# A change to a kernel

A Trainium2 kernel in raw Bass. Each change is traced through the code before it is run; then its result is given, and at the end why.

## The inputs

From the reference program:

~~~python
kernel_name = 'mk_lm_tower_d1_tok_ids768_r4_78b94b'
~~~

The reference program's inputs, by name, type and shape:

~~~text
x: int32 [16, 128]
mask_BS_i1_0: int32 [16, 128]
L0_tok_word_emb: float32 [50257, 192]
L0_tok_pos_emb: float32 [512, 192]
L0_tok_type_emb: float32 [2, 192]
L0_tok_ln_gamma: float32 [192]
L0_tok_ln_beta: float32 [192]
L0_attn_w_qkv: float32 [576, 192]
L0_attn_w_proj: float32 [192, 192]
L0_attn_b_proj: float32 [192]
L0_ffn_Wsc: float32 [192, 4]
L0_ffn_bsc: float32 [4]
L0_ffn_W1c: float32 [4, 192, 768]
L0_ffn_b1c: float32 [4, 768]
L0_ffn_W2c: float32 [4, 768, 192]
L0_ffn_b2c: float32 [4, 192]
L0_ffn_Wsu: float32 [192, 4]
L0_ffn_bsu: float32 [4]
L0_ffn_W1u: float32 [4, 192, 768]
L0_ffn_b1u: float32 [4, 768]
L0_ffn_W2u: float32 [4, 768, 192]
L0_ffn_b2u: float32 [4, 192]
~~~

## The kernel

This version passes the check below. Parts that the changes do not touch are left out, as marked.

~~~python
from contextlib import ExitStack
import concourse.bass as bass
from concourse import mybir
F32 = mybir.dt.float32
F16 = mybir.dt.float16
BF16 = mybir.dt.bfloat16
I32 = mybir.dt.int32
ALU = mybir.AluOpType
ACT = mybir.ActivationFunctionType
AX = mybir.AxisListType.X
ds = bass.ds
P = 128
SEQS = 16
NT = SEQS
N = NT * P
D = 192
D2 = D - P
DX = 2 * P
HEADS = 12
HD = D // HEADS
RG = 4
CH = HEADS // RG
QC = CH * P
F = 768
FC = F // P
E = 4
CAP = N // E
HB = 6
TC = NT + E - 1
TU = (N - CAP) // P + E - 1
TT = TC + TU
EPS = 1e-5
XS = 2.0 ** 11
VS = 2.0 ** -3
UN = 1.0 / (XS * XS)
SCORE = HD ** -0.5
WE = 2 * F + FC * D
W1 = 3 * F
W2 = FC * D
LEVELS = 7
STEPS = 15
AHEAD = 4
GB = AHEAD + 2
YB = 3
def upto(engine, semaphore, count):
    if not isinstance(count, int) or count > 0:
        engine.wait_ge(semaphore, count)
def clip(count, most):
    return min(count, most) if isinstance(count, int) else count
def within(i, n):
    return not isinstance(i, int) or 0 <= i < n
def build(nc, ids, types, word, pos, type_emb, gamma, beta, wqkvp, b_proj,
          wr, br, wexp, b1, b2, xrows, out):
    with ExitStack() as ctx:
        def sb(name, shape, dt):
            return ctx.enter_context(nc.sbuf_tensor(name, shape, dt))
        def sem(name):
            return ctx.enter_context(nc.semaphore(name))
        ident = sb("ident", [P, P], F32)
        before = sb("before", [P, P], F16)
        ones = sb("ones", [P, P], F16)
        low_rows = sb("low_rows", [P, 1], F32)
        low_heads_i = sb("low_heads_i", [P, 1], I32)
        low_heads = sb("low_heads", [P, 1], F32)
        minus_half = sb("minus_half", [P, 1], F32)
        iota_s = sb("iota_s", [P, P], F32)
# ... lines 67 to 80 left out
        b2_sb = sb("b2_sb", [P, 2 * E, D], F32)
        AC = 2 * QC + D + D
        w_hi = sb("w_hi", [P, AC], F16)
        w_lo = sb("w_lo", [P, AC], F16)
        w_mix = sb("w_mix", [P, AC], F16)
        w_tmp = sb("w_tmp", [P, AC], F16)
        stage = sb("stage", [P, 2, WE], F32)
        e_w = sb("e_w", [P, 2 * E, W1], F16)
        e_2 = sb("e_2", [P, 2 * E, W2], F32)
        masked = sb("masked", [P, F], F16)
        w1 = sb("w1", [P, 2, W1], F16)
        we = sb("we", [P, 2, D], F32)
        hg = sb("hg", [P, D], F32)
# ... lines 94 to 107 left out
        t_lo = sb("t_lo", [P, 2 * DX], F16)
        warm = sb("warm", [1, 1], F32)
        q_sb = sb("q_sb", [P, 2, QC], F32)
        k_sb = sb("k_sb", [P, 2, QC], F32)
        v_sb = sb("v_sb", [P, 2, HEADS, 2 * HD], F32)
        o_t = sb("o_t", [P, QC], F32)
        rawmax = sb("rawmax", [P, RG, CH], F32)
        negmax = sb("negmax", [P, RG, CH], F32)
        probs = sb("probs", [P, RG, CH, P], F32)
        probs_t = sb("probs_t", [P, RG, CH, P], F32)
        rden = sb("rden", [P, HEADS, 1], F32)
        h2 = sb("h2", [P, 2, D], F32)
        xg = sb("xg", [P, GB, DX], F32)
# ... lines 121 to 138 left out
        pm_rec = sb("pm_rec", [P, R2], F32)
        scale = sb("scale", [P, R2], F32)
        pm_c = sb("pm_c", [P, NT], F32)
        keys = sb("keys", [P, NT, E], F32)
# ... lines 143 to 163 left out
        slot_lo = sb("slot_lo", [P, NT], I32)
        slot_hf = sb("slot_hf", [P, NT], F32)
        slot_lf = sb("slot_lf", [P, NT], F32)
        valid = sb("valid", [P, NT], F32)
        tokv = sb("tokv", [P, NT], F32)
        scv = sb("scv", [P, NT], F32)
        st = stage[:, :, :].rearrange("p a n -> p (a n)")
        oh_s = st[:, 0:N // 2].bitcast(F16).rearrange("p (t s) -> p t s", t=NT)
        at0 = N // 2 + 3 * F
        oh_t = st[:, at0:at0 + NT * TC].rearrange("p (i t) -> p i t", i=NT)
        oh_m = st[:, at0 + NT * TC:at0 + 2 * NT * TC].bitcast(F16).rearrange("p (i a t) -> p i a t", i=NT, a=2)
        inv = sb("inv", [P, 2, TC], F32)
        empty = sb("empty", [P, TC], F32)
# ... lines 177 to 180 left out
        slot_scale = sb("slot_scale", [P, TT], F32)
        act = st[:, N // 2:N // 2 + 2 * F].rearrange("p (a f) -> p a f", a=2)
        bank = ctx.enter_context(nc.psum_tensor("bank", [P, 8, 512], F32))
        V_BANK, X2_BANK, T_BANK, Q_BANK = 4, 5, 6, 7
        s_ids, s_emb, s_small, s_wqkv, s_biases, s_b2 = sem("s_ids"), sem("s_emb"), sem("s_small"), sem("s_wqkv"), sem("s_biases"), sem("s_b2")
        s_exp = [sem("s_exp0"), sem("s_exp1")]
        s_exp2 = sem("s_exp2")
        s_word = sem("s_word")
# ... lines 189 to 191 left out
        s_const, s_pconst, s_types, s_pt = sem("s_const"), sem("s_pconst"), sem("s_types"), sem("s_pt")
        s_dconst = sem("s_dconst")
        s_whi, s_wsplit, s_ehi, s_esplit = sem("s_whi"), sem("s_wsplit"), sem("s_ehi"), sem("s_esplit")
        s_warm = sem("s_warm")
        s_tsel, s_e0 = sem("s_tsel"), sem("s_e0")
# ... lines 197 to 201 left out
        s_hg, s_h, s_bias, s_xn = sem("s_hg"), sem("s_h"), sem("s_bias"), sem("s_xn")
        s_T, s_Thi, s_Tlo = sem("s_T"), sem("s_Thi"), sem("s_Tlo")
        s_Q, s_K, s_VY = sem("s_Q"), sem("s_K"), sem("s_VY")
        s_q, s_k = sem("s_q"), sem("s_k")
        s_v, s_h2 = sem("s_v"), sem("s_h2")
        s_S = [sem(f"s_S{r}") for r in range(RG)]
        s_max, s_nmax = sem("s_max"), sem("s_nmax")
        s_P = [sem(f"s_P{r}") for r in range(RG)]
        s_PT = [sem(f"s_PT{r}") for r in range(RG)]
        s_PTe = [sem(f"s_PTe{r}") for r in range(RG)]
        s_OT, s_OB = sem("s_OT"), sem("s_OB")
        s_O, s_rd, s_att = sem("s_O"), sem("s_rd"), sem("s_att")
        s_xn2 = sem("s_xn2")
# ... lines 215 to 225 left out
        s_Y, s_yb, s_y = sem("s_Y"), sem("s_yb"), sem("s_y")
        N_CONST = 9
        wide = lambda t: t.rearrange("p t d -> p (t d)")
        def steps(engine, body):
            for i in range(-3, NT + 4):
                body(i, i % 2)
        def has_piece(i):
            return within(i, 4 * E)
        def lookup(engine, found, first, n):
            got = nc.values_load_multi_w_load_instructions(
                experts[0:1, ds(first, n)], engines=[engine], min_val=0, max_val=2 * E - 1,
                skip_runtime_bounds_check_because="a count of E - 1 comparisons, plus 0 or E")[1]
            for m in range(n):
                found[first + m] = got[m]
        block = ctx.enter_context(nc.Block())
        @block.sync
        def _(sp):
            sp.dma_start(ids_sb[:, :], ids).then_inc(s_ids, 16)
            sp.dma_start(types_sb[:, :], types).then_inc(s_emb, 16)
            sp.dma_start(wide(ty[:, :, :]), type_emb.broadcast_to([P, 2 * D])).then_inc(s_emb, 16)
            sp.dma_start(pos_sb[:, :], pos).then_inc(s_emb, 16)
            sp.dma_start(st[:, 0:AC], wqkvp[0]).then_inc(s_wqkv, 16)
            sp.dma_start(st[:, AC:2 * AC], wqkvp[1]).then_inc(s_wqkv, 16)
            sp.dma_start(gamma_sb[:, :], gamma.broadcast_to([P, D])).then_inc(s_small, 16)
            sp.dma_start(beta_sb[:, :], beta.broadcast_to([P, D])).then_inc(s_small, 16)
            sp.dma_start(bproj_sb[:, :], b_proj.broadcast_to([P, D])).then_inc(s_small, 16)
            sp.wait_ge(s_word, 16)
            sp.dma_start(wr_sb[:, :, :], wr).then_inc(s_biases, 16)
            sp.dma_start(br_sb[:, :], br.broadcast_to([P, 2 * E])).then_inc(s_biases, 16)
            sp.dma_start(b1_sb[:, :, :], b1).then_inc(s_biases, 16)
            def load_expert(x):
                if x == 1:
                    sp.wait_ge(s_wsplit, 2)
                upto(sp, s_esplit, 2 * (x - 1))
                sp.dma_start(stage[:, 1 - x % 2, 0:2 * F], wexp[:, x * WE:x * WE + 2 * F]).then_inc(s_exp[x % 2], 16)
                sp.dma_start(e_2[:, x, :], wexp[:, x * WE + 2 * F:(x + 1) * WE]).then_inc(s_exp2, 16)
            sp.wait_ge(s_word, 16 * 2)
            load_expert(0)
            def body(i, par):
                if has_piece(i + 1) and par == 1 and i > 0:
                    load_expert((i + 1) // 2)
                if within(i - 2, NT):
                    b = i - 2
                    sp.wait_ge(s_h2, b + 1)
                    upto(sp, s_out0, 16 * b)
                    sp.dma_start(out[ds(b * P, P), :], h2[:, par, :]).then_inc(s_out0, 16)
                    sp.wait_ge(s_xn2, 2 * b + 2)
                    upto(sp, s_x, 16 * b)
                    sp.dma_start(xrows[ds(b * P, P), :], xn2[:, par, :]).then_inc(s_x, 16)
            steps(sp, body)
            sp.dma_start(wide(b2_sb[:, :, :]), b2.broadcast_to([P, 2 * E * D])).then_inc(s_b2, 16)
        @block.gpsimd
        def _(pool):
            pool.memset(minus_half[:, :], -0.5).then_inc(s_const, 1)
            pool.memset(ident[:, :], 0.0).then_inc(s_pconst, 1)
            pool.memset(ones[:, :], 1.0).then_inc(s_pconst, 1)
            pool.memset(low_rows[:, :], 0.0).then_inc(s_pconst, 1)
            pool.wait_ge(s_pconst, 3)
            pool.affine_select(out=ident[:, :], in_=ident[:, :], compare_op=ALU.not_equal, fill=1.0,
# ... lines 285 to 287 left out
            pool.wait_ge(s_const, 3)
            pool.memset(low_rows[P // 2:P, :], XS).then_inc(s_const, 1)
            pool.wait_ge(s_const, 4)
            pool.iota(low_heads_i[:, :], pattern=[[0, 1]], base=0, channel_multiplier=1).then_inc(s_const, 1)
            pool.wait_ge(s_emb, 16 * 3)
            pool.tensor_tensor(pos_sb[:, :], pos_sb[:, :], ty[:, 0, :], ALU.add).then_inc(s_pt, 1)
            pool.tensor_tensor(ty[:, 1, :], ty[:, 1, :], ty[:, 0, :], ALU.subtract).then_inc(s_pt, 1)
            pool.tensor_copy(types_f[:, :], types_sb[:, :]).then_inc(s_types, 1)
            pool.wait_ge(s_ids, 16)
# ... lines 297 to 299 left out
            def embed(j, par):
                pool.tensor_tensor(we[:, par, :], ty[:, 1, :], types_f[:, ds(j, 1)].broadcast_to([P, D]),
                                   ALU.mult).then_inc(s_tsel, 1)
                pool.wait_ge(s_tsel, j + 1)
                pool.tensor_tensor(we[:, par, :], we[:, par, :], pos_sb[:, :], ALU.add).then_inc(s_e0, 1)
                pool.wait_ge(s_e0, j + 1)
                pool.indirect_dma_start(
                    out=we[:, par, :], out_offset=None, in_=word,
                    in_offset=bass.IndirectOffsetOnAxis(ap=ids_sb[:, j:j + 1], axis=0),
                    compute_op=ALU.add).then_inc(s_word, 16)
            def rstd_of(n, count):
                pool.wait_ge(s_mv[n], count)
                pool.tensor_scalar(vare[:, n, :], mv[:, n, 1:2], EPS, None, ALU.add).then_inc(s_ve[n], 1)
                if n > 0:
                    pool.tensor_scalar(mneg[:, n, :], mv[:, n, 0:1], -1.0, None, ALU.mult).then_inc(s_mneg[n], 1)
                pool.wait_ge(s_ve[n], count)
                pool.tensor_tensor(rstd[:, n, :], vare[:, n, :], minus_half[:, :], ALU.pow).then_inc(s_rs[n], 1)
            def centred(to, source, n, count, done):
                pool.wait_ge(s_rs[n], count)
                pool.wait_ge(s_mneg[n], count)
                for lo, at in ((0, 0), (P, D)):
                    pool.tensor_scalar(to[:, at:at + D - lo], source[:, lo:], mneg[:, n, :], rstd[:, n, :],
                                       ALU.add, ALU.mult).then_inc(done, 1)
# ... lines 323 to 326 left out
            def body(i, par):
                j = i + 3
                if within(j, NT):
                    rstd_of(0, j + 1)
                    rstd_of(1, j + 1)
                    upto(pool, s_T, j - 1)
                    centred(xn[:, j % 2, :], h[:, j % HB, :], 1, j + 1, s_xn)
                    if within(j + 2, NT):
                        pool.wait_ge(s_hg, j + 1)
                        pool.wait_ge(s_word, 16 * (j + 2))
                        embed(j + 2, j % 2)
                if within(i - 2, NT):
                    rstd_of(2, i - 1)
                    upto(pool, s_X2, i - 3)
                    upto(pool, s_x, 16 * (i - 3))
                    centred(xn2[:, par, :], h2[:, par, :], 2, i - 1, s_xn2)
# ... lines 343 to 354 left out
            def gather(g):
                if g in (0, TC):
                    pool.wait_ge(s_route, 1 + (g == TC))
                upto(pool, s_XT, g - GB + 1)
                pool.indirect_dma_start(
                    out=xg[:, g % GB, :], out_offset=None, in_=xrows,
                    in_offset=bass.IndirectOffsetOnAxis(ap=idx_in[:, g:g + 1], axis=0)).then_inc(s_gather[g % GB], 16)
            def scatter(o):
                if o in (0, TC):
                    pool.wait_ge(s_route_out, 1 + (o == TC))
                if o == TC:
                    for n in range(YB):
                        pool.wait_ge(s_scatter[n], 16 * len(range(n, TC, YB)))
                pool.wait_ge(s_y, o + 1)
                pool.indirect_dma_start(
                    out=out, out_offset=bass.IndirectOffsetOnAxis(ap=idx_out[:, o:o + 1], axis=0),
                    in_=y[:, o % YB, :], in_offset=None, bounds_check=N - 1, oob_is_err=False,
                    compute_op=ALU.add).then_inc(s_scatter[o % YB], 16)
            for g in range(AHEAD):
# ... lines 374 to 382 left out
        def _(act_e):
            act_e.wait_ge(s_wqkv, 32)
            act_e.wait_ge(s_const, 5)
            act_e.activation(w_hi[:, :], st[:, 0:AC], ACT.Copy, scale=XS).then_inc(s_whi, 1)
            act_e.activation(w_tmp[:, :], st[:, AC:2 * AC], ACT.Copy, scale=low_rows[:, :]).then_inc(s_whi, 1)
            act_e.activation(warm[:, :], ident[0:1, 0:1], ACT.Exp).then_inc(s_warm, 1)
            act_e.wait_ge(s_warm, 1)
            act_e.wait_ge(s_dconst, 1)
            def body(i, par):
                def exps(r):
                    if within(i, NT):
                        act_e.wait_ge(s_nmax, 2 * i + r // 2 + 1)
                        upto(act_e, s_PT[r], i)
                        for c in range(CH):
                            ins = act_e.activation(probs[:, r, c, :], bank[:, r, c * P:(c + 1) * P], ACT.Exp,
                                                   bias=negmax[:, r, c:c + 1], scale=SCORE)
                        ins.then_inc(s_P[r], 1)
                def evac_pt(r):
                    if within(i, NT):
                        act_e.wait_ge(s_PT[r], i + 1)
                        upto(act_e, s_O, i)
                        act_e.activation(probs_t[:, r, :, :].rearrange("p c k -> p (c k)"),
                                         bank[:, r, 0:QC], ACT.Copy).then_inc(s_PTe[r], 1)
                if within(i - 1, NT):
                    act_e.wait_ge(s_O, i)
                    upto(act_e, s_OB, i - 1)
                    act_e.activation(o_t[:, :], bank[:, Q_BANK, 0:QC], ACT.Copy).then_inc(s_OT, 1)
                if within(i - 4, NT):
                    act_e.wait_ge(s_X2, i - 3)
                    upto(act_e, s_VY, i + 1)
                    act_e.activation(x2t[:, :, :].rearrange("p a t -> p (a t)"), bank[:, X2_BANK, 0:DX],
                                     ACT.Copy).then_inc(s_x2t, 1)
                if has_piece(i):
                    x = i // 2
                    act_e.wait_ge(s_exp[x % 2], 16 * (x // 2 + 1))
                    if par == 0:
                        act_e.activation(e_w[:, x, 0:F], stage[:, 1 - x % 2, 0:F], ACT.Copy, scale=XS).then_inc(s_ehi, 1)
                    else:
                        upto(act_e, s_esplit, i - 1)
                        act_e.activation(masked[:, :], stage[:, 1 - x % 2, F:2 * F], ACT.Copy,
                                         scale=low_rows[:, :]).then_inc(s_ehi, 1)
                exps(0)
                exps(1)
                if within(i + 1, NT):
                    act_e.wait_ge(s_K, i + 2)
                    upto(act_e, s_S[RG - 1], i)
                    act_e.activation(k_sb[:, 1 - par, :], bank[:, T_BANK, 0:QC], ACT.Copy,
                                     scale=UN).then_inc(s_k, 1)
                exps(2)
                if within(i + 1, NT):
                    act_e.wait_ge(s_Q, i + 2)
                    act_e.activation(q_sb[:, 1 - par, :], bank[:, Q_BANK, 0:QC], ACT.Copy,
                                     scale=low_heads[:, :]).then_inc(s_q, 1)
                evac_pt(0)
                exps(3)
                evac_pt(1)
                evac_pt(2)
                if within(i + 2, NT + 3):
                    act_e.wait_ge(s_T, i + 3)
                    upto(act_e, s_VY, i + 2)
                    lo, hi = (0 if within(i + 2, NT) else DX), (2 * DX if within(i - 1, NT) else DX)
                    act_e.activation(t_hi[:, lo:hi], bank[:, T_BANK, lo:hi], ACT.Copy, scale=XS).then_inc(s_Thi, 1)
                evac_pt(3)
            steps(act_e, body)
# ... lines 447 to 450 left out
            def rows_hi(t):
                act_e.wait_ge(s_XT, t + 1)
                upto(act_e, s_H[1], t - 1)
                act_e.activation(xg_hi[:, t % 2, :], bank[:, 4, 0:DX], ACT.Copy,
                                 scale=XS).then_inc(s_xhi, 1)
            found = {}
            act_e.wait_ge(s_route, 1)
            lookup(mybir.EngineType.Activation, found, 0, TC)
            rows_hi(0)
            for t in range(TT):
                par = t % 2
                if t == TC - 1:
                    act_e.wait_ge(s_route, 2)
                    lookup(mybir.EngineType.Activation, found, TC, TU)
                if t + 1 < TT:
                    rows_hi(t + 1)
                upto(act_e, s_Y, t - 1)
                for half in range(2):
                    act_e.wait_ge(s_H[half], t + 1)
                    for f in range(half * 3, half * 3 + 3):
                        ins = act_e.activation(
                            act[:, par, f * P:(f + 1) * P],
                            bank[:, 2 * par + half, (f % 3) * P:(f % 3 + 1) * P],
                            ACT.Gelu, bias=b1_sb[:, ds(found[t], 1), f:f + 1].rearrange("p a b -> p (a b)"),
                            scale=UN)
                    ins.then_inc(s_g[half], 1)
        @block.vector
        def _(dve):
            stt = dve.scalar_tensor_tensor
            dve.wait_ge(s_const, 5)
            dve.tensor_scalar(low_heads_i[:, :], low_heads_i[:, :], HD, None, ALU.bitwise_and).then_inc(s_r, 1)
            dve.wait_ge(s_r, 1)
            dve.memset(v_sb[:, :, :, HD:], 1.0).then_inc(s_v, 1)
            dve.wait_ge(s_v, 1)
            dve.tensor_scalar(low_heads[:, :], low_heads_i[:, :], UN / HD, None, ALU.mult).then_inc(s_dconst, 1)
            dve.wait_ge(s_whi, 1)
            stt(out=w_lo[:, :], in0=st[:, 0:AC], scalar=XS, in1=w_hi[:, :], op0=ALU.mult,
                op1=ALU.subtract).then_inc(s_wsplit, 1)
            dve.wait_ge(s_whi, 2)
            stt(out=w_mix[:, :], in0=st[:, AC:2 * AC], scalar=XS, in1=w_tmp[:, :], op0=ALU.mult,
                op1=ALU.subtract).then_inc(s_wsplit, 1)
            def bn_stats(n, source, ready, count):
                dve.wait_ge(ready, count)
                dve.bn_stats(out=stats[:, n, :], in_=source).then_inc(s_st[n], 1)
            def bn_aggr(n, count, used, used_count):
                upto(dve, used, used_count)
                dve.wait_ge(s_st[n], count)
                dve.bn_aggr(out=mv[:, n, :], in_=stats[:, n, :]).then_inc(s_mv[n], 1)
            def body(i, par):
                j, k = i + 3, i + 1
                def maxima(r):
                    if within(i, NT):
                        dve.wait_ge(s_S[r], i + 1)
                        dve.tensor_reduce(rawmax[:, r, :], bank[:, r, 0:QC].rearrange("p (c k) -> p c k", c=CH),
                                          AX, ALU.max, negate=True).then_inc(s_max, 1)
                def scaled(r0, r1):
                    if within(i, NT):
                        dve.wait_ge(s_max, RG * i + r1)
                        upto(dve, s_P[r1 - 1], i)
                        dve.tensor_scalar(negmax[:, r0:r1, :], rawmax[:, r0:r1, :], SCORE, None,
                                          ALU.mult).then_inc(s_nmax, 1)
                if within(j, NT):
                    dve.wait_ge(s_mv[0], j + 1)
                    upto(dve, s_h, j)
                    stt(out=hg[:, :], in0=we[:, j % 2, :], scalar=mv[:, 0, 0:1], in1=gamma_sb[:, :],
                        op0=ALU.subtract, op1=ALU.mult).then_inc(s_hg, 1)
                maxima(0)
                maxima(1)
                if within(i - 1, NT):
                    dve.wait_ge(s_OB, i)
                    o = bank[:, X2_BANK, 0:QC].rearrange("p (h e) -> p h e", h=HEADS)
                    dve.reciprocal(rden[:, :, :], o[:, :, HD:HD + 1]).then_inc(s_rd, 1)
                scaled(0, 2)
                if within(i - 1, NT):
                    dve.wait_ge(s_rd, i)
                    dve.wait_ge(s_T, i + 2)
                    for h0, at in ((0, 0), (P // HD, D)):
                        n = HEADS - h0
                        dve.tensor_tensor(att[:, at:at + n * HD].rearrange("p (h e) -> p h e", h=n),
                                          o[:, h0:HEADS, 0:HD], rden[:, h0:HEADS, :].broadcast_to([P, n, HD]),
                                          ALU.mult).then_inc(s_att, 1)
                maxima(2)
                maxima(3)
                if within(j, NT):
                    dve.wait_ge(s_rs[0], j + 1)
                    dve.wait_ge(s_hg, j + 1)
                    upto(dve, s_xn, 2 * (j - HB + 1))
                    stt(out=h[:, j % HB, :], in0=hg[:, :], scalar=rstd[:, 0, :], in1=beta_sb[:, :],
                        op0=ALU.mult, op1=ALU.add).then_inc(s_h, 1)
                scaled(2, RG)
                if within(j, NT):
                    bn_stats(1, h[:, j % HB, :], s_h, j + 1)
                if within(j, NT):
                    bn_aggr(1, j + 1, s_xn, 2 * j)
                if within(k, NT + 5):
                    dve.wait_ge(s_VY, i + 2)
                if within(k, NT):
                    upto(dve, s_O, i)
                    dve.tensor_scalar(v_sb[:, 1 - par, :, 0:HD],
                                      bank[:, V_BANK, 0:D].rearrange("p (h e) -> p h e", h=HEADS),
                                      UN * VS, None, ALU.mult).then_inc(s_v, 1)
                if within(i - 2, NT):
                    upto(dve, s_out0, 16 * (i - 3))
                    upto(dve, s_xn2, 2 * (i - 3))
                    stt(out=h2[:, par, :], in0=bank[:, V_BANK, D:2 * D], scalar=UN / VS,
                        in1=h[:, (i - 2) % HB, :], op0=ALU.mult, op1=ALU.add).then_inc(s_h2, 1)
                if within(i - 4, NT):
                    dve.tensor_copy(wide(logits[:, ds(i - 4, 1), :]),
                                    bank[:, V_BANK, QC:QC + 2 * E]).then_inc(s_lg, 1)
                if within(i - 2, NT):
                    bn_stats(2, h2[:, par, :], s_h2, i - 1)
                if has_piece(i):
                    dve.wait_ge(s_ehi, i + 1)
                    x, half = i // 2, slice(par * F, (par + 1) * F)
                    high = masked[:, :] if par else e_w[:, x, 0:F]
                    stt(out=e_w[:, x, F + par * F:2 * F + par * F], in0=stage[:, 1 - x % 2, half], scalar=XS, in1=high,
                        op0=ALU.mult, op1=ALU.subtract).then_inc(s_esplit, 1)
                if within(i - 2, NT):
                    bn_aggr(2, i - 1, s_xn2, 2 * (i - 2))
                if within(j + 1, NT):
                    bn_stats(0, we[:, (j + 1) % 2, :], s_word, 16 * (j + 2))
                if within(i + 2, NT + 3):
                    dve.wait_ge(s_Thi, i + 3)
                    lo, hi = (0 if within(i + 2, NT) else DX), (2 * DX if within(i - 1, NT) else DX)
                    stt(out=t_lo[:, lo:hi], in0=bank[:, T_BANK, lo:hi], scalar=XS, in1=t_hi[:, lo:hi],
                        op0=ALU.mult, op1=ALU.subtract).then_inc(s_Tlo, 1)
                if within(j + 1, NT):
                    bn_aggr(0, j + 2, s_rs[0], j + 1)
            dve.wait_ge(s_small, 16 * 3)
            bn_stats(0, we[:, 0, :], s_word, 16)
            bn_aggr(0, 1, s_rs[0], 0)
            dve.memset(row_xs[:, :], XS).then_inc(s_bias, 1)
            dve.tensor_scalar(bias_f[:, 0, :], bproj_sb[:, :], VS / UN / XS, None, ALU.mult).then_inc(s_bias, 1)
            dve.wait_ge(s_bias, 2)
            dve.tensor_copy(bias_h[:, 0, :], bias_f[:, 0, :]).then_inc(s_bias, 1)
            dve.wait_ge(s_bias, 3)
            dve.tensor_tensor(bias_f[:, 1, :], bias_f[:, 0, :], bias_h[:, 0, :], ALU.subtract).then_inc(s_bias, 1)
            dve.tensor_scalar(bias_m[:, 0, :], bias_h[:, 0, :], ident[:, 0:1], None, ALU.mult).then_inc(s_bias, 1)
            dve.wait_ge(s_bias, 5)
            dve.tensor_copy(bias_h[:, 1, :], bias_f[:, 1, :]).then_inc(s_bias, 1)
            dve.wait_ge(s_bias, 6)
            stt(out=bias_m[:, 1, :], in0=bias_h[:, 1, :], scalar=ident[:, 1:2], in1=bias_m[:, 0, :], op0=ALU.mult,
                op1=ALU.add).then_inc(s_bias, 1)
            dve.tensor_tensor(bias_f[:, 1, :], bias_f[:, 1, :], bias_h[:, 1, :], ALU.subtract).then_inc(s_bias, 1)
            dve.wait_ge(s_bias, 8)
            stt(out=bias_rows[:, :], in0=bias_f[:, 1, :], scalar=ident[:, 2:3], in1=bias_m[:, 1, :], op0=ALU.mult,
                op1=ALU.add).then_inc(s_bias, 1)
            steps(dve, body)
            count = [1]
            def own(*written):
                for ins in written:
                    ins.then_inc(s_r, 1)
                count[0] += len(written)
                dve.wait_ge(s_r, count[0])
# ... lines 605 to 611 left out
            dve.wait_ge(s_rd, NT + 1)
            own(dve.tensor_tensor(lg[:, :, :], by_router, spread(top[:, :], R2), ALU.subtract))
            dve.wait_ge(s_ex, 1)
            own(dve.tensor_reduce(den[:, :], ex[:, :, :], AX, ALU.add))
# ... lines 616 to 634 left out
            def route_in(u):
                if u == 0:
                    dve.tensor_copy(ohx[:, 0:NT, :], oh_r[:, :, 0, :]).then_inc(s_ohx, 1)
                    return
                dve.wait_ge(s_rank, 1)
                own(stt(out=late[:, 0, :, :], in0=bank[:, 7, 0:NT * E].rearrange("p (i e) -> p i e", e=E),
                        scalar=float(CAP), in1=rkx[:, 0:NT, :], op0=ALU.is_ge, op1=ALU.mult),
                    dve.tensor_tensor(late[:, 1, :, :], under[:, :, :], oh_r[:, :, 0, :], ALU.mult))
                own(dve.tensor_tensor(late[:, 2, :, :], late[:, 0, :, :], late[:, 1, :, :], ALU.add))
                own(dve.tensor_reduce(dropped[:, :], late[:, 2, :, :], AX, ALU.add))
                dve.tensor_tensor(ohx[:, 0:NT, :], oh_r[:, :, 1, :], spread(dropped[:, :], NT),
                                  ALU.mult).then_inc(s_ohx, 1)
# ... lines 647 to 683 left out
            def route_out(u):
                n_t, t0 = (TC, 0) if u == 0 else (TU, TC)
                dve.wait_ge(s_inv, u + 1)
                own(dve.tensor_copy(inv[:, :, 0:n_t],
                                    bank[:, 7, 256:256 + 2 * n_t].rearrange("p (a t) -> p a t", a=2)))
                dve.tensor_scalar(idx_in[:, t0:t0 + n_t], inv[:, 0, 0:n_t], -1.0, 0.0, ALU.add,
                                  ALU.max).then_inc(s_route, 1)
                own(dve.tensor_scalar(empty[:, 0:n_t], inv[:, 0, 0:n_t], 0.0, float(2 * N), ALU.is_equal, ALU.mult),
                    dve.tensor_copy(slot_scale[:, t0:t0 + n_t], inv[:, 1, 0:n_t]))
                own(stt(out=out_f[:, 0:n_t], in0=inv[:, 0, 0:n_t], scalar=-1.0, in1=empty[:, 0:n_t],
                        op0=ALU.add, op1=ALU.add))
                dve.tensor_copy(idx_out[:, t0:t0 + n_t], out_f[:, 0:n_t]).then_inc(s_route_out, 1)
# ... lines 696 to 699 left out
            def thresholds(level):
                now, old = level % 2, (level - 1) % 2
                if level > 0:
                    dve.wait_ge(s_cnt, level)
                    own(stt(out=passed[:, old, :, 0:STEPS],
                            in0=bank[:, 6, 0:E * STEPS].rearrange("p (e m) -> p e m", e=E), scalar=float(CAP),
                            in1=cand[:, old, :, :], op0=ALU.is_ge, op1=ALU.mult))
                    own(dve.tensor_reduce(passed[:, now, :, STEPS], passed[:, old, :, :], AX, ALU.max))
                if level < LEVELS:
                    own(stt(out=cand[:, now, :, :], in0=iota_m[:, :].unsqueeze(1).broadcast_to([P, E, STEPS]),
                            scalar=2.0 ** (-3 - 4 * level),
                            in1=passed[:, now, :, STEPS:].broadcast_to([P, E, STEPS]), op0=ALU.mult, op1=ALU.add))
                    dve.tensor_tensor(above[:, now, :, :].rearrange("p i (e m) -> p i e m", e=E),
                                      keys[:, :, :].unsqueeze(3).broadcast_to([P, NT, E, STEPS]),
                                      cand[:, now, :, :].unsqueeze(1).broadcast_to([P, NT, E, STEPS]),
                                      ALU.is_ge).then_inc(s_above, 1)
            def ranks_in():
                limit = passed[:, LEVELS % 2, :, STEPS].unsqueeze(1).broadcast_to([P, NT, E])
                own(dve.tensor_tensor(over[:, :, :], keys[:, :, :], limit, ALU.is_gt),
                    dve.tensor_tensor(same[:, :, :], keys[:, :, :], limit, ALU.is_equal),
                    dve.tensor_tensor(under[:, :, :], keys[:, :, :], limit, ALU.is_lt))
                own(dve.tensor_reduce(n_over[:, :], over[:, :, :].rearrange("p i e -> p e i"), AX, ALU.add))
                own(dve.tensor_copy(rkx[:, NT, :], n_over[:, :]))
                dve.tensor_tensor(rkx[:, 0:NT, :], same[:, :, :], oh_r[:, :, 0, :], ALU.mult).then_inc(s_rkx, 1)
            def copy_w1(t):
                upto(dve, s_H[1], t - 1)
                dve.tensor_copy(w1[:, t % 2, :], wide(e_w[:, ds(found[t], 1), 0:W1])).then_inc(s_w1, 1)
            def rows_lo(t):
                dve.wait_ge(s_xhi, t + 1)
                stt(out=xg_lo[:, t % 2, :], in0=bank[:, 4, 0:DX], scalar=XS,
                    in1=xg_hi[:, t % 2, :], op0=ALU.mult, op1=ALU.subtract).then_inc(s_xlo, 1)
            def rows_out(o):
                if o == TC:
                    dve.wait_ge(s_route_out, 2)
                dve.wait_ge(s_Y, o + 1)
                upto(dve, s_y, o)
                dve.tensor_tensor(yb[:, :], bank[:, 5, 0:D], wide(b2_sb[:, ds(found[o], 1), :]), ALU.add).then_inc(s_yb, 1)
                if o >= YB:
                    dve.wait_ge(s_scatter[o % YB], 16 * (o // YB))
                dve.wait_ge(s_yb, o + 1)
                dve.tensor_scalar(y[:, o % YB, :], yb[:, :], slot_scale[:, o:o + 1], None, ALU.mult).then_inc(s_y, 1)
            dve.wait_ge(s_b2, 16)
            found = {}
# ... lines 743 to 747 left out
            for t in range(TT + 2):
                if t == TC - 1:
                    dve.wait_ge(s_route, 2)
                    lookup(mybir.EngineType.DVE, found, TC, TU)
                if 0 <= t - 2:
                    rows_out(t - 2)
                if t + 1 < TT:
                    rows_lo(t + 1)
                    copy_w1(t + 1)
                if t <= LEVELS:
                    thresholds(t)
                if t == LEVELS:
                    ranks_in()
                if t == LEVELS + 1:
                    route_in(1)
                if t == LEVELS + 2:
# ... lines 764 to 769 left out
        def _(pe):
            pe.wait_ge(s_const, 5)
            pe.wait_ge(s_wsplit, 2)
            def transposed(b, at, rows):
                pe.transpose(bank[:, b, at:at + P], rows[:, 0:P], ident[:, :])
                return pe.transpose(bank[:, b, at + P:at + DX], rows[:, P:DX], ident[:, :])
            def five(out_ap, terms):
                for n, (lhs, rhs) in enumerate(terms):
                    ins = pe.matmul(out_ap, lhs, rhs, start=(n == 0), stop=(n == 4))
                return ins
            def parts(col, n):
                return w_hi[:, col:col + n], w_lo[:, col:col + n], w_mix[:, col:col + n]
            def body(i, par):
                j, k = i + 2, i + 1
                def scores():
                    if within(i, NT):
                        pe.wait_ge(s_q, i + 1)
                        pe.wait_ge(s_k, i + 1)
                        for r in range(RG):
                            upto(pe, s_PTe[r], i)
                        for c in range(CH):
                            cols = slice(c * P, (c + 1) * P)
                            for r in range(RG):
                                rows = slice(32 * r, 32 * r + 32)
                                ins = pe.matmul(bank[:, r, cols], q_sb[rows, par, cols], k_sb[rows, par, cols],
                                                start=True, stop=True)
                                if c == CH - 1:
                                    ins.then_inc(s_S[r], 1)
                def heads_of(c, base, b, done):
                    if within(k, NT):
                        hi, lo, mix = parts(base + c * P, P)
                        ins = five(bank[:, b, c * P:(c + 1) * P],
                                   ((hi, x0h), (lo, x0h), (hi, x0l), (mix, x1h), (mix, x1l)))
                        if c == CH - 1:
                            ins.then_inc(done, 1)
                def keys(c):
                    if within(k, NT) and c == 0:
                        pe.wait_ge(s_Tlo, i + 2)
                    heads_of(c, QC, T_BANK, s_K)
                def queries(c):
                    if within(k, NT) and c == 0:
                        upto(pe, s_OT, i)
                    heads_of(c, 0, Q_BANK, s_Q)
# ... lines 813 to 827 left out
                def transposes(r):
                    if within(i, NT):
                        pe.wait_ge(s_P[r], i + 1)
                        for c in range(CH):
                            ins = pe.transpose(bank[:, r, c * P:(c + 1) * P], probs[:, r, c, :], ident[:, :])
                        ins.then_inc(s_PT[r], 1)
                def weighted(pair):
                    if within(i, NT):
                        for r in pair:
                            pe.wait_ge(s_PTe[r], i + 1)
                        for c in range(CH):
                            for r in pair:
                                ins = pe.matmul(bank[32 * r:32 * r + 32, Q_BANK, c * P:(c + 1) * P],
                                                v_sb[:, par, RG * c + r, :], probs_t[:, r, c, :],
                                                start=True, stop=True)
                        if RG - 1 in pair:
                            ins.then_inc(s_O, 1)
# ... lines 845 to 875 left out
                if within(j, NT + 3):
                    upto(pe, s_k, clip(i + 2, NT))
                    upto(pe, s_Tlo, i + 2)
                    if within(j, NT):
                        pe.wait_ge(s_xn, 2 * j + 2)
                        ins = transposed(T_BANK, 0, xn[:, par, :])
                    if within(i - 1, NT):
                        pe.wait_ge(s_att, 2 * i)
                        ins = transposed(T_BANK, DX, att[:, :])
                    ins.then_inc(s_T, 1)
                transposes(3)
# ... lines 887 to 901 left out
            def counts(of, done):
                at = bank[:, 7, 0:(NT + 1) * E]
                pe.matmul(at, before[:, :], of[:, :, :].rearrange("p i e -> p (i e)"), start=True, stop=False)
                for n in range(NT):
                    pe.matmul(bank[:, 7, (n + 1) * E:(NT + 1) * E], ones[:, :],
                              of[:, n:n + 1, :].broadcast_to([P, NT - n, E]), start=False, stop=False,
                              skip_group_check=True)
                ins = pe.matmul(at, ones[:, :], of[:, NT:, :].broadcast_to([P, NT + 1, E]), start=False, stop=True)
                ins.then_inc(done, 1)
            def invert(u):
                n_t = TC if u == 0 else TU
                pe.wait_ge(s_perm, u + 1)
                at = bank[:, 7, 256:256 + 2 * n_t].rearrange("p (a t) -> p a t", a=2)
                for n in range(NT):
                    ins = pe.matmul(at, oh_s[:, n, :], oh_m[:, n, :, 0:n_t], start=(n == 0), stop=(n == NT - 1))
                ins.then_inc(s_inv, 1)
            pe.wait_ge(s_ohx, 1)
            counts(ohx, s_pre)
            invert(0)
            pe.wait_ge(s_esplit, 4 * E)
            pe.wait_ge(s_exp2, 16 * 2 * E)
            pe.wait_ge(s_route, 1)
            def rows_t(t):
                pe.wait_ge(s_gather[t % GB], 16 * (t // GB + 1))
                upto(pe, s_xlo, t)
                ins = transposed(4, 0, xg[:, t % GB, :])
                ins.then_inc(s_XT, 1)
# ... lines 929 to 931 left out
            for t in range(TT + 1):
# ... lines 933 to 952 left out
                if t < TT:
# ... lines 954 to 956 left out
                    pe.wait_ge(s_w1, t + 1)
                    for half in range(2):
                        upto(pe, s_g[half], t - 1)
                        for f in range(3 * half, 3 * half + 3):
                            hi, lo, mix = (w1[:, par, n * F + f * P:n * F + (f + 1) * P] for n in range(3))
                            ins = five(bank[:, 2 * par + half, (f % 3) * P:(f % 3 + 1) * P],
                                       ((hi, x0h), (lo, x0h), (hi, x0l), (mix, x1h), (mix, x1l)))
                        ins.then_inc(s_H[half], 1)
                if 0 <= t - 1:
                    o = t - 1
# ... lines 967 to 974 left out
_ORDER = ["ids", "types", "word", "pos", "type_emb", "gamma", "beta", "wqkvp", "b_proj", "wr", "br",
          "wexp", "b1", "b2"]
def kernel(**inputs):
# ... lines 978 to 991 left out
    def halves(w):
        return np.stack([w[:P], np.concatenate([w[P:], w[P:]])])
# ... lines 994 to 1009 left out
    for name in _ORDER:
        arrays[f"in_{name}"] = np.ascontiguousarray(laid[name])
        args.append(nc.dram_tensor(f"in_{name}", laid[name].shape, mb.dt.from_np(laid[name].dtype),
                                   kind="ExternalInput").ap())
    args.append(nc.dram_tensor("xrows", (N, DX), mb.dt.float32).ap())
    out = nc.dram_tensor("out_0", (N, D), mb.dt.float32, kind="ExternalOutput").ap()
# ... lines 1016 to 1019 left out
~~~

## The check

Each version is built for the chip and then run in the instruction-level simulator with its race detector on. The run must end, and the outputs must be finite and agree with the reference within bounds. A version can fail by a data race, a semaphore race, a deadlock, NaN or inf, wrong values, a read of memory that it has not written, or a refusal by the build. The simulator fills memory that was never written with NaN and refuses most reads of bytes that still belong to an earlier tile.

## Change 1, to the kernel above

~~~diff
--- before.py
+++ after.py
@@ -84,7 +84,8 @@
         w_lo = sb("w_lo", [P, AC], F16)
         w_mix = sb("w_mix", [P, AC], F16)
         w_tmp = sb("w_tmp", [P, AC], F16)
-        stage = sb("stage", [P, 2, WE], F32)
+        stage = sb("stage", [P, 4096], F32)
+        w1_f = sb("w1_f", [P, 2, 2 * F], F32)
         e_w = sb("e_w", [P, 2 * E, W1], F16)
         e_2 = sb("e_2", [P, 2 * E, W2], F32)
         masked = sb("masked", [P, F], F16)
@@ -111,7 +112,6 @@
         k_sb = sb("k_sb", [P, 2, QC], F32)
         v_sb = sb("v_sb", [P, 2, HEADS, 2 * HD], F32)
         o_t = sb("o_t", [P, QC], F32)
-        rawmax = sb("rawmax", [P, RG, CH], F32)
         negmax = sb("negmax", [P, RG, CH], F32)
         probs = sb("probs", [P, RG, CH, P], F32)
         probs_t = sb("probs_t", [P, RG, CH, P], F32)
@@ -167,7 +167,7 @@
         valid = sb("valid", [P, NT], F32)
         tokv = sb("tokv", [P, NT], F32)
         scv = sb("scv", [P, NT], F32)
-        st = stage[:, :, :].rearrange("p a n -> p (a n)")
+        st = stage
         oh_s = st[:, 0:N // 2].bitcast(F16).rearrange("p (t s) -> p t s", t=NT)
         at0 = N // 2 + 3 * F
         oh_t = st[:, at0:at0 + NT * TC].rearrange("p (i t) -> p i t", i=NT)
@@ -205,7 +205,7 @@
         s_q, s_k = sem("s_q"), sem("s_k")
         s_v, s_h2 = sem("s_v"), sem("s_h2")
         s_S = [sem(f"s_S{r}") for r in range(RG)]
-        s_max, s_nmax = sem("s_max"), sem("s_nmax")
+        s_max = sem("s_max")
         s_P = [sem(f"s_P{r}") for r in range(RG)]
         s_PT = [sem(f"s_PT{r}") for r in range(RG)]
         s_PTe = [sem(f"s_PTe{r}") for r in range(RG)]
@@ -229,8 +229,8 @@
         def steps(engine, body):
             for i in range(-3, NT + 4):
                 body(i, i % 2)
-        def has_piece(i):
-            return within(i, 4 * E)
+        at_step = {i: n for n, i in enumerate((-1, 2, 5, 8, 11, 14, 16, 17))}
+        at_tile = {i: 2 * E + n for n, i in enumerate((8, 11, 12, 13, 14, 15, 16, 17))}
         def lookup(engine, found, first, n):
             got = nc.values_load_multi_w_load_instructions(
                 experts[0:1, ds(first, n)], engines=[engine], min_val=0, max_val=2 * E - 1,
@@ -253,17 +253,19 @@
             sp.dma_start(wr_sb[:, :, :], wr).then_inc(s_biases, 16)
             sp.dma_start(br_sb[:, :], br.broadcast_to([P, 2 * E])).then_inc(s_biases, 16)
             sp.dma_start(b1_sb[:, :, :], b1).then_inc(s_biases, 16)
-            def load_expert(x):
-                if x == 1:
-                    sp.wait_ge(s_wsplit, 2)
+            def load_first(x):
                 upto(sp, s_esplit, 2 * (x - 1))
-                sp.dma_start(stage[:, 1 - x % 2, 0:2 * F], wexp[:, x * WE:x * WE + 2 * F]).then_inc(s_exp[x % 2], 16)
+                sp.dma_start(w1_f[:, x % 2, :], wexp[:, x * WE:x * WE + 2 * F]).then_inc(s_exp[x % 2], 16)
+            def load_second(x):
                 sp.dma_start(e_2[:, x, :], wexp[:, x * WE + 2 * F:(x + 1) * WE]).then_inc(s_exp2, 16)
             sp.wait_ge(s_word, 16 * 2)
-            load_expert(0)
+            load_first(0)
+            load_first(1)
             def body(i, par):
-                if has_piece(i + 1) and par == 1 and i > 0:
-                    load_expert((i + 1) // 2)
+                if at_step.get(i - 1, 0) in (1, 3):
+                    load_first(at_step[i - 1] // 2 + 2)
+                if within(i - 1, 4 * E) and par == 1:
+                    load_second((i - 1) // 2)
                 if within(i - 2, NT):
                     b = i - 2
                     sp.wait_ge(s_h2, b + 1)
@@ -274,6 +276,8 @@
                     sp.dma_start(xrows[ds(b * P, P), :], xn2[:, par, :]).then_inc(s_x, 16)
             steps(sp, body)
             sp.dma_start(wide(b2_sb[:, :, :]), b2.broadcast_to([P, 2 * E * D])).then_inc(s_b2, 16)
+            for x in range(E, 2 * E):
+                load_first(x)
         @block.gpsimd
         def _(pool):
             pool.memset(minus_half[:, :], -0.5).then_inc(s_const, 1)
@@ -388,14 +392,23 @@
             act_e.activation(warm[:, :], ident[0:1, 0:1], ACT.Exp).then_inc(s_warm, 1)
             act_e.wait_ge(s_warm, 1)
             act_e.wait_ge(s_dconst, 1)
+            def piece_hi(n):
+                x = n // 2
+                act_e.wait_ge(s_exp[x % 2], 16 * (x // 2 + 1))
+                if n % 2 == 0:
+                    act_e.activation(e_w[:, x, 0:F], w1_f[:, x % 2, 0:F], ACT.Copy, scale=XS).then_inc(s_ehi, 1)
+                else:
+                    upto(act_e, s_esplit, n - 1)
+                    act_e.activation(masked[:, :], w1_f[:, x % 2, F:2 * F], ACT.Copy,
+                                     scale=low_rows[:, :]).then_inc(s_ehi, 1)
             def body(i, par):
                 def exps(r):
                     if within(i, NT):
-                        act_e.wait_ge(s_nmax, 2 * i + r // 2 + 1)
+                        act_e.wait_ge(s_max, RG * i + r + 1)
                         upto(act_e, s_PT[r], i)
                         for c in range(CH):
                             ins = act_e.activation(probs[:, r, c, :], bank[:, r, c * P:(c + 1) * P], ACT.Exp,
-                                                   bias=negmax[:, r, c:c + 1], scale=SCORE)
+                                                   bias=negmax[:, r, c:c + 1], scale=1.0)
                         ins.then_inc(s_P[r], 1)
                 def evac_pt(r):
                     if within(i, NT):
@@ -412,22 +425,10 @@
                     upto(act_e, s_VY, i + 1)
                     act_e.activation(x2t[:, :, :].rearrange("p a t -> p (a t)"), bank[:, X2_BANK, 0:DX],
                                      ACT.Copy).then_inc(s_x2t, 1)
-                if has_piece(i):
-                    x = i // 2
-                    act_e.wait_ge(s_exp[x % 2], 16 * (x // 2 + 1))
-                    if par == 0:
-                        act_e.activation(e_w[:, x, 0:F], stage[:, 1 - x % 2, 0:F], ACT.Copy, scale=XS).then_inc(s_ehi, 1)
-                    else:
-                        upto(act_e, s_esplit, i - 1)
-                        act_e.activation(masked[:, :], stage[:, 1 - x % 2, F:2 * F], ACT.Copy,
-                                         scale=low_rows[:, :]).then_inc(s_ehi, 1)
+                if i in at_step:
+                    piece_hi(at_step[i])
                 exps(0)
                 exps(1)
-                if within(i + 1, NT):
-                    act_e.wait_ge(s_K, i + 2)
-                    upto(act_e, s_S[RG - 1], i)
-                    act_e.activation(k_sb[:, 1 - par, :], bank[:, T_BANK, 0:QC], ACT.Copy,
-                                     scale=UN).then_inc(s_k, 1)
                 exps(2)
                 if within(i + 1, NT):
                     act_e.wait_ge(s_Q, i + 2)
@@ -464,6 +465,8 @@
                     lookup(mybir.EngineType.Activation, found, TC, TU)
                 if t + 1 < TT:
                     rows_hi(t + 1)
+                if t in at_tile:
+                    piece_hi(at_tile[t])
                 upto(act_e, s_Y, t - 1)
                 for half in range(2):
                     act_e.wait_ge(s_H[half], t + 1)
@@ -482,7 +485,7 @@
             dve.wait_ge(s_r, 1)
             dve.memset(v_sb[:, :, :, HD:], 1.0).then_inc(s_v, 1)
             dve.wait_ge(s_v, 1)
-            dve.tensor_scalar(low_heads[:, :], low_heads_i[:, :], UN / HD, None, ALU.mult).then_inc(s_dconst, 1)
+            dve.tensor_scalar(low_heads[:, :], low_heads_i[:, :], UN * SCORE / HD, None, ALU.mult).then_inc(s_dconst, 1)
             dve.wait_ge(s_whi, 1)
             stt(out=w_lo[:, :], in0=st[:, 0:AC], scalar=XS, in1=w_hi[:, :], op0=ALU.mult,
                 op1=ALU.subtract).then_inc(s_wsplit, 1)
@@ -496,31 +499,31 @@
                 upto(dve, used, used_count)
                 dve.wait_ge(s_st[n], count)
                 dve.bn_aggr(out=mv[:, n, :], in_=stats[:, n, :]).then_inc(s_mv[n], 1)
+            def piece_lo(n):
+                x = n // 2
+                dve.wait_ge(s_ehi, n + 1)
+                high = masked[:, :] if n % 2 else e_w[:, x, 0:F]
+                stt(out=e_w[:, x, F + n % 2 * F:2 * F + n % 2 * F], in0=w1_f[:, x % 2, n % 2 * F:(n % 2 + 1) * F],
+                    scalar=XS, in1=high, op0=ALU.mult, op1=ALU.subtract).then_inc(s_esplit, 1)
             def body(i, par):
                 j, k = i + 3, i + 1
                 def maxima(r):
                     if within(i, NT):
                         dve.wait_ge(s_S[r], i + 1)
-                        dve.tensor_reduce(rawmax[:, r, :], bank[:, r, 0:QC].rearrange("p (c k) -> p c k", c=CH),
+                        upto(dve, s_P[r], i)
+                        dve.tensor_reduce(negmax[:, r, :], bank[:, r, 0:QC].rearrange("p (c k) -> p c k", c=CH),
                                           AX, ALU.max, negate=True).then_inc(s_max, 1)
-                def scaled(r0, r1):
-                    if within(i, NT):
-                        dve.wait_ge(s_max, RG * i + r1)
-                        upto(dve, s_P[r1 - 1], i)
-                        dve.tensor_scalar(negmax[:, r0:r1, :], rawmax[:, r0:r1, :], SCORE, None,
-                                          ALU.mult).then_inc(s_nmax, 1)
                 if within(j, NT):
                     dve.wait_ge(s_mv[0], j + 1)
                     upto(dve, s_h, j)
                     stt(out=hg[:, :], in0=we[:, j % 2, :], scalar=mv[:, 0, 0:1], in1=gamma_sb[:, :],
                         op0=ALU.subtract, op1=ALU.mult).then_inc(s_hg, 1)
-                maxima(0)
-                maxima(1)
+                for r in range(RG):
+                    maxima(r)
                 if within(i - 1, NT):
                     dve.wait_ge(s_OB, i)
                     o = bank[:, X2_BANK, 0:QC].rearrange("p (h e) -> p h e", h=HEADS)
                     dve.reciprocal(rden[:, :, :], o[:, :, HD:HD + 1]).then_inc(s_rd, 1)
-                scaled(0, 2)
                 if within(i - 1, NT):
                     dve.wait_ge(s_rd, i)
                     dve.wait_ge(s_T, i + 2)
@@ -529,19 +532,20 @@
                         dve.tensor_tensor(att[:, at:at + n * HD].rearrange("p (h e) -> p h e", h=n),
                                           o[:, h0:HEADS, 0:HD], rden[:, h0:HEADS, :].broadcast_to([P, n, HD]),
                                           ALU.mult).then_inc(s_att, 1)
-                maxima(2)
-                maxima(3)
                 if within(j, NT):
                     dve.wait_ge(s_rs[0], j + 1)
                     dve.wait_ge(s_hg, j + 1)
                     upto(dve, s_xn, 2 * (j - HB + 1))
                     stt(out=h[:, j % HB, :], in0=hg[:, :], scalar=rstd[:, 0, :], in1=beta_sb[:, :],
                         op0=ALU.mult, op1=ALU.add).then_inc(s_h, 1)
-                scaled(2, RG)
                 if within(j, NT):
                     bn_stats(1, h[:, j % HB, :], s_h, j + 1)
                 if within(j, NT):
                     bn_aggr(1, j + 1, s_xn, 2 * j)
+                if within(k, NT):
+                    dve.wait_ge(s_K, k + 1)
+                    upto(dve, s_S[RG - 1], i)
+                    dve.tensor_scalar(k_sb[:, 1 - par, :], bank[:, T_BANK, 0:QC], UN, None, ALU.mult).then_inc(s_k, 1)
                 if within(k, NT + 5):
                     dve.wait_ge(s_VY, i + 2)
                 if within(k, NT):
@@ -559,12 +563,8 @@
                                     bank[:, V_BANK, QC:QC + 2 * E]).then_inc(s_lg, 1)
                 if within(i - 2, NT):
                     bn_stats(2, h2[:, par, :], s_h2, i - 1)
-                if has_piece(i):
-                    dve.wait_ge(s_ehi, i + 1)
-                    x, half = i // 2, slice(par * F, (par + 1) * F)
-                    high = masked[:, :] if par else e_w[:, x, 0:F]
-                    stt(out=e_w[:, x, F + par * F:2 * F + par * F], in0=stage[:, 1 - x % 2, half], scalar=XS, in1=high,
-                        op0=ALU.mult, op1=ALU.subtract).then_inc(s_esplit, 1)
+                if i in at_step:
+                    piece_lo(at_step[i])
                 if within(i - 2, NT):
                     bn_aggr(2, i - 1, s_xn2, 2 * (i - 2))
                 if within(j + 1, NT):
@@ -754,6 +754,8 @@
                 if t + 1 < TT:
                     rows_lo(t + 1)
                     copy_w1(t + 1)
+                if t in at_tile:
+                    piece_lo(at_tile[t])
                 if t <= LEVELS:
                     thresholds(t)
                 if t == LEVELS:
@@ -918,7 +920,7 @@
             pe.wait_ge(s_ohx, 1)
             counts(ohx, s_pre)
             invert(0)
-            pe.wait_ge(s_esplit, 4 * E)
+            pe.wait_ge(s_esplit, 2 * E)
             pe.wait_ge(s_exp2, 16 * 2 * E)
             pe.wait_ge(s_route, 1)
             def rows_t(t):
~~~

### Trace

1. Diff by hunk.
- `stage` shrinks from [P,2,WE] to [P,4096] F32. `w1_f` [P,2,2F] F32 is new. `rawmax` and `s_nmax` go, and `st = stage`.
- `has_piece` gives way to `at_step` (pieces 0..7) and `at_tile` (pieces 8..15).
- SP splits `load_expert` into `load_first` (w1_f, `s_exp`) and `load_second` (e_2, `s_exp2`). `load_first` of experts 4..7 comes after the steps.
- ACT gains `piece_hi`, `exps` waits on `s_max` with scale 1.0, and the k_sb evacuation is removed.
- DVE: SCORE moves into `low_heads`, `piece_lo` is added, `maxima` writes `negmax`, `scaled` goes, and the k_sb evacuation is added. Both tile loops gain pieces.
- PE waits for `s_esplit` 2E instead of 4E.

2. Does every view of `st` fit 4096 columns? AC = 768+384 = 1152, so the weights use 0:2304. `oh_s` is 0:1024 and `act` is 1024:2560. at0 = 1024+2304 = 3328. With TC = 19, `oh_t` ends at 3632 and `oh_m` at 3936. All printed views fit. The bodies of route_one_hots and route_tiles are left out.

3. Space. `stage` drops from 21504 to 16384 bytes and `w1_f` adds 12288, while `rawmax` frees 48: net +7120 bytes per partition. The printed large buffers come to about 162 KiB or less, led by `e_w` 36864, `e_2` 36864, `stage` 16384 and `w1_f` 12288. The whole total cannot be formed, since declarations are left out. Nothing printed shows an overflow of the roughly 208 KiB.

4. Is the softmax still the same function? `low_heads` becomes (p & 16)·UN·SCORE/16, so q carries SCORE = 0.25, and bank r holds scaled scores. `tensor_reduce(..., negate=True)` gives minus the maximum of those, and `Exp` uses scale 1.0 with that bias. This is the same expression, and a factor of 0.25 is exact in binary.

5. Ordering of `negmax`. Reduce r of tile i raises `s_max` to 4i+r+1, in DVE order, and `exps(r)` waits `RG * i + r + 1`. For i=0, r=0 that is 1; for i=15, r=3 it is 64. The rewrite waits `upto(dve, s_P[r], i)`, after the exps of tile i-1. While ACT reads bank r, DVE may read bank r+1, a different bank. PE writes bank r again only after `s_P[r]`, and that exp already followed the reduce.

6. Removed ACT block: the waits that went with it are `s_K >= i+2` and `s_S[3] >= i`. The second also protected `q_sb[:, 1 - par]`, which scores(i-1) reads. Is that slot now overwritten too soon? `exps(3)` of step i-1 waits `s_max >= 4i`; the reduce behind that value waited `s_S[3] >= i`. The last score matmul for r=3 raises `s_S[3]`, and the Trainium skill's TensorE page says matmuls complete in program order. So all scores of tile i-1 are done before the q write. At i=-1 and i=0 nothing older is read.

7. Moved k evacuation. `dve.wait_ge(s_K, k + 1)` is i+2: 1 at i=-1, 16 at i=14. `upto(dve, s_S[RG - 1], i)` covers the k_sb slot. T_BANK is next written after PE's `upto(pe, s_k, clip(i + 2, NT))`, and ACT's t_hi read waits `s_T >= i+3`, which comes later still. No T_BANK collision follows. ACT's t_hi overwrite is also behind the keys matmuls, through `s_T`. The operands are legal: PSUM fp32 in, SBUF out.

8. Can that placement cycle? In DVE step i, before k, the waits are `s_S`, `s_P[r] >= i`, `s_OB >= i`, `s_T >= i+2`, `s_rs[0]` and `s_xn >= 2j`.
- `s_P[3] >= i` is ACT step i-1, behind q evacuation and `evac_pt(0)` of that step, which need only PE step i-1.
- `s_T >= i+2` is PE step i-1.
- `s_OB >= i` must precede PE's `s_att >= 2i`, hence precedes the T transposes that need `s_k`.
- `s_rs[0] >= j+1` is at the head of Pool step i, which needs DVE step i-1.
- `s_K` needs `s_Tlo >= i+2`, from DVE step i-1.

The old ACT wait on `s_K` stood before `exps(2)`, so K did not depend on `exps(2)` and `exps(3)` of that step. The printed waits form no cycle; part of PE's body is left out.

9. Step pieces and loads. Pieces 0..7 run at i = -1, 2, 5, 8, 11, 14, 16, 17, all inside range(-3, 20). SP loads experts 0 and 1 first, expert 2 at i=3 after `s_esplit` 2, and expert 3 at i=9 after 4. Those counts mean both halves of the slot's previous expert are finished. The default 0 of `get` is not in (1, 3). `load_second` runs at i = 1, 3, …, 15 for x = 0..7, reaching `s_exp2` = 128 as PE waits. Each `s_exp` semaphore has one load in flight, since the next follows the previous one's use.

10. Tile pieces 8..15 run at t = 8, 11..17. `load_first(4..7)` wait 6, 8, 10, 12. Count 10 comes at t=11, before expert 6 at t=14. Count 12 comes at t=13, before expert 7 at t=16. `masked` waits n-1: piece 9 waits 8, 13 waits 12, 15 waits 14 (t=15). ACT's piece at t stands after `rows_hi(t+1)` and before the wait for `s_H` t+1, while DVE has passed `rows_lo(t+1)`. No circular wait appears. The b2 load is issued before these SP waits, so DVE's `s_b2` is met.

11. Slices in `piece_lo`: n even writes e_w F:2F, n odd writes 2F:3F, from the matching half of w1_f, as before.

12. Does `copy_w1` read an unfinished expert? Tiles 0..18 use experts 0..3 ("plus 0 or E"), finished by piece 7. Tile 19 is copied at t=18, after piece 15 at t=17. The ACT part is covered by `s_ehi` 16. The DVE part needs completion, since the Trainium skill's VectorE page warns that DRAIN does not protect same-engine reads. `rows_out(16)` at t=18 issues the `yb` add later than piece 15 and waits `s_yb >= 17` before the copy. That completed later instruction on a strict FIFO engine closes it.

13. ACT writes e_w of experts 4..7 while DVE reads through `ds(found[t], 1)`. Actual addresses are disjoint; only a checker that took the declared range 0..7 would object. PE reads `w1` behind `s_w1`, so `s_esplit` 8 suffices for the first tiles.

14. Weighing. No printed line yields a fault. The riskiest new access is the dynamic read of e_w beside pieces 8..15, closed by the expert split at TC and the `s_yb` wait. What remains is hidden use of `st`, the space total and how the detector treats the dynamic slice. The forecast is a pass.

Verdict before the run: it passes the check (chance of passing: 79 in 100).

### Result

The version passed the check. It also gave the right result on a Trainium2 chip.

## Why change 1 passed

A near version deadlocked:

~~~text
DeadlockException: Deadlock detected!
simulate(): machine quiescent with 7 timeline(s) still parked — deadlock:
  Core 0: SP waits for DVE, DVE waits for SP.
  Core 0: SP is stuck at I-177 (DMACopy, kernel.py:258): s_esplit (Sem129) is 8 and must be >= 10. DVE I-4701 (TensorScalarPtr, kernel.py:503) would add 1, but comes 99 instructions after I-4415, where DVE is stuck; 7 more instructions would add to it.
  Core 0: DVE is stuck at I-4415 (EventSemaphore, just before kernel.py:235): s_b2 (Sem105) is 0 and must be >= 16. SP I-182 (DMACopy, kernel.py:277) would add 16, but comes 4 instructions after I-177, where SP is stuck.
[cut]
~~~

From that version to this one:

~~~diff
--- before.py
+++ after.py
@@ -254,14 +254,17 @@
             sp.dma_start(br_sb[:, :], br.broadcast_to([P, 2 * E])).then_inc(s_biases, 16)
             sp.dma_start(b1_sb[:, :, :], b1).then_inc(s_biases, 16)
-            def load_expert(x):
+            def load_first(x):
                 upto(sp, s_esplit, 2 * (x - 1))
                 sp.dma_start(w1_f[:, x % 2, :], wexp[:, x * WE:x * WE + 2 * F]).then_inc(s_exp[x % 2], 16)
+            def load_second(x):
                 sp.dma_start(e_2[:, x, :], wexp[:, x * WE + 2 * F:(x + 1) * WE]).then_inc(s_exp2, 16)
             sp.wait_ge(s_word, 16 * 2)
-            load_expert(0)
-            load_expert(1)
+            load_first(0)
+            load_first(1)
             def body(i, par):
                 if at_step.get(i - 1, 0) in (1, 3):
-                    load_expert(at_step[i - 1] // 2 + 2)
+                    load_first(at_step[i - 1] // 2 + 2)
+                if within(i - 1, 4 * E) and par == 1:
+                    load_second((i - 1) // 2)
                 if within(i - 2, NT):
                     b = i - 2
@@ -273,7 +276,7 @@
                     sp.dma_start(xrows[ds(b * P, P), :], xn2[:, par, :]).then_inc(s_x, 16)
             steps(sp, body)
+            sp.dma_start(wide(b2_sb[:, :, :]), b2.broadcast_to([P, 2 * E * D])).then_inc(s_b2, 16)
             for x in range(E, 2 * E):
-                load_expert(x)
-            sp.dma_start(wide(b2_sb[:, :, :]), b2.broadcast_to([P, 2 * E * D])).then_inc(s_b2, 16)
+                load_first(x)
         @block.gpsimd
         def _(pool):
~~~

The easiest break is the SP stream after `steps(sp, body)`. `load_first(x)` for experts 4 to 7 waits `s_esplit` 6, 8, 10 and 12, but the step loop supplies only 8. Counts 9 to 16 come from `piece_lo` inside DVE's tile loop, which stands behind `dve.wait_ge(s_b2, 16)`. The b2 load now precedes those waits, so DVE can enter the loop.

In the near version it followed `load_expert(x)`. Its message shows exactly that cycle: SP at I-177 needs `s_esplit` 10 and has 8, while DVE at I-4415 needs `s_b2` 16 from SP I-182, four instructions after I-177. Count 10 is the wait of expert 6.

The split also matters. PE waits `s_exp2` for 128 before its tile loop. With the old pairing, a stop at expert 6 leaves only six second-layer loads issued, at most 96, so moving b2 alone would likely leave PE, and through it DVE, stuck (not run). Now `load_second` issues all eight at i = 1, 3, …, 15, with no `s_esplit` wait of its own. The rule comes from the code's waits and the message: an in-order issuer must not hold a load behind a wait that needs that load.

The trace in hindsight. The forecast was right. Step 10 decided it: "The b2 load is issued before these SP waits"; step 9 supplies the other half, `s_exp2` = 128 from the step loop. Recounted: pieces 8 to 15 at t = 8, 11 to 17; count 10 at t=11 before expert 6 at t=14; count 12 at t=13 before expert 7 at t=16. Step 8 rested partly on PE lines left out, step 3 on a partial space total, step 2 on unseen views of `st`, step 12 on the expert split that only the reason string in `lookup` states. The pass settles the doubts on space, the step-loop cycle and the detector's view of the dynamic `e_w` slice in step 13.

To carry over. When a change moves the work that frees a load buffer into a later loop, list every load queued behind the waits on that work. Check that none of them is needed, by any engine, to enter that loop.
